# Relational graph convolution with gated residual, layer normalisation and ternary projection

A Trainium2 kernel in raw Bass, and a series of changes to it. Each change is traced through the code, then its result is given.

The loops in `LOOPS` run 20 weight units over ten node tiles of 125 rows, and a gate phase with two more weight halves follows. Weights stream through the four slots of `w_stage`; the scalar engine makes `w_hi`, Pool makes `w_lo`, and the tensor engine forms each product from three matmuls into alternating `yb` banks. During the later units, edge messages that were gathered into `gslot` are scaled, split and matrix-multiplied with one-hot rows in `mb` banks, and the vector engine adds each finished pair into `agg`. The gate phase combines gate, `Rr`, `Xx` and `Zz` half by half, normalises the result into `Xn` and stores both, with `A`, `Xx`, `Zz` and `Xn` double-buffered. Each engine runs its own stream, and hand-written semaphore counts order all of them.

## The inputs

The reference program's inputs, by name, type and shape:

~~~text
x: float32 [1250, 1024]
src: int32 [20000]
dst: int32 [20000]
edge_type_8: int32 [20000]
L0_gnn_weight: float32 [8, 1024, 1024]
L0_gnn_root: float32 [1024, 1024]
L0_gnn_bias: float32 [1024]
L0_gnn_w_gate: float32 [2048, 1024]
L0_gnn_b_gate: float32 [1024]
L0_ffn_weight: float32 [1024, 1024]
L0_ffn_gamma: float32 [1024]
L0_ffn_beta: float32 [1024]
~~~

## The kernel

This version passes the check below. Parts that the changes do not touch are left out, as marked.

~~~python
import contextlib
from contextlib import ExitStack
import concourse.bass as bass
from concourse import mybir
F32, F32R = mybir.dt.float32, mybir.dt.float32r
F16, BF16, I32 = mybir.dt.float16, mybir.dt.bfloat16, mybir.dt.int32
ALU = mybir.AluOpType
ACT = mybir.ActivationFunctionType
AX = mybir.AxisListType
P = 128
N, D, R, E = 1250, 1024, 8, 20000
TP = 125
NT = N // TP
KT = D // P
H = 512
NH = D // H
EC = E // TP
PAIRS = (E + NT * (2 * P - 1)) // (2 * P)
CH = 2 * PAIRS
AHEAD = 4
GS = 2 * AHEAD
CHX = CH + GS
STG = 4
NB = 5
LN_EPS = 1e-5
MAGIC = 1.5 * 2.0 ** 23
assert PAIRS % AHEAD == 0 and EC % NB == 0
def build(nc, x, src, dst, etype, wall, bias, bgate, wffn, gamma, beta, out):
    ctx = ExitStack()
    with ctx:
        def sb(name, shape, dt):
            return ctx.enter_context(nc.sbuf_tensor(name, shape, dt))
        def sem(name):
            return ctx.enter_context(nc.semaphore(name))
        y_dram = [nc.dram_tensor(f"y_dram{j}", [R * N, H], F32, kind="Internal").ap() for j in range(NH)]
        rz_dram = nc.dram_tensor("rz_dram", [2 * NH * N, H], F32, kind="Internal").ap()
        agg_dram = nc.dram_tensor("agg_dram", [N, H], F32, kind="Internal").ap()
        inv_dram = nc.dram_tensor("inv_dram", [P * NT * R, 1], F32, kind="Internal").ap()
        tern_dram = nc.dram_tensor("tern_dram", [KT * P, D], BF16, kind="Internal").ap()
        y2_dram = nc.dram_tensor("y2_dram", [N, D], F32, kind="Internal").ap()
        xn_dram = nc.dram_tensor("xn_dram", [N, D], F32, kind="Internal").ap()
# ... lines 42 to 65 left out
        def bank(name):
            return ctx.enter_context(nc.psum_tensor(name, [P, H], F32))
# ... lines 68 to 74 left out
        MB = len(mb)
        big = agg[:, :, :].rearrange("p t c -> p (t c)")
        gbig = gath[:, :, :].rearrange("p s c -> p (s c)")
        T = [big[:, i * D:(i + 1) * D] for i in range(5)]
        G = [gbig[:, i * D:(i + 1) * D] for i in range(3)]
        EV = evict[:, :, :].rearrange("p s c -> p (s c)")
# ... lines 81 to 122 left out
        msg_hi_done = sem("msg_hi_done")
        msg_lo_done = sem("msg_lo_done")
        agg_mm = sem("agg_mm")
        agg_added = sem("agg_added")
        root_added = sem("root_added")
        ul_in = sem("ul_in")
        s_bg = sem("s_bg")
        up_in = sem("up_in")
        ur_out = sem("ur_out")
        w_kept = sem("w_kept")
        u_summed = sem("u_summed")
        a_in = [sem("a_in0"), sem("a_in1")]
        x_in = [sem("x_in0"), sem("x_in1")]
        z_in = [sem("z_in0"), sem("z_in1")]
# ... lines 137 to 172 left out
        OHW = NB * (P + 2 * CH + CH + TP + 3 + NT * R)
        def batch_slot(s):
            at, res = s * OHW, []
            for w in (P, 2 * CH, CH, TP + 3, NT * R):
                res.append(big16[:, at:at + NB * w].rearrange("p (c w) -> p c w", c=NB))
                at += NB * w
            return res
# ... lines 180 to 183 left out
        WS = w_stage[:, :, :].rearrange("p s c -> p (s c)")
        A = [G[0], G[1]]
# ... lines 186 to 191 left out
        E_ORDER = [NT - 2, NT - 1] + list(range(NT - 2))
# ... lines 193 to 195 left out
        XA = T + G + [X0, X1]
        TR_BEFORE = [(0, 1), (2,), (3, 4), (5, 6, 7), (8, 9)] + [()] * 5
        LN_GROUPS = ((0, 3), (3, NT))
# ... lines 199 to 206 left out
        gmx, qinv = smc(0), smc(1)
        outscale, gms = smc(2), smc(3)
        rows = lambda ap, t: ap[t * TP:(t + 1) * TP, :]
        rz_v = rz_dram.rearrange("(u n) c -> n u c", u=2 * NH)
        f = lambda ap: ap.bitcast(F32)
        pairs_b1 = [0] + [2 if m % 4 == 3 and m < 32 else 1 for m in range(1, 4 * NT - 3)] + [0] * 3
        pairs_c1 = [0] * 2 + [3, 2] * (NT - 1)
        pairs_c2 = [3, 2] * (NT - 2) + [3] + [0] * 3
        assert 2 * sum(pairs_b1) == PAIRS and sum(pairs_c1) + sum(pairs_c2) == PAIRS
        LOOPS = (
            (0, 1, 2, None, None),
            (2, 1, 2, None, None),
            (4, 2, 2, None, None),
            (8, 2, 4, pairs_b1, 0),
            (16, 1, 2, pairs_c1, 1), (18, 1, 2, pairs_c2, 1))
        ROOT_R = 17
        def stored(u):
            return (u - 1 if isinstance(u, int) and u > ROOT_R else u) * NT
        def loop(eng, iters):
            return eng.Fori(0, iters) if iters > 1 else contextlib.nullcontext(0)
        def sorts(n, s, m):
            return n == 2 and s * NT + m < EC // NB // 2
        block = ctx.enter_context(nc.Block())
        def with_pairs(n, s, m):
            pairs = LOOPS[n][3]
            if pairs is None:
                return []
            at = sum(pairs[:s * NT + m])
            return range(at, at + pairs[s * NT + m])
        def with_chunks(n, s, m):
            pairs = with_pairs(n, s, m)
            if not pairs:
                return []
            first, last = 2 * pairs[0], 2 * (pairs[-1] + 1)
            if LOOPS[n][4] == 1:
                if len(pairs) == 2:
                    first -= 1
                elif last < 2 * sum(LOOPS[n][3]):
                    last -= 1
            return range(first, last)
        def places(count):
            return PLACES.get(count, [KT - 1 - (count - 1 - q) * 6 // count for q in range(count)])
        PLACES = {5: (2, 3, 5, 6, 7)}
        def before(n):
            return sum(lp[1] * sum(lp[3]) for lp in LOOPS[:n] if lp[3] and lp[4] == LOOPS[n][4])
        def lo_half(dve, n0, t):
            for h in range(2):
                dve.wait_ge(tr_hi, n0 + h + 1)
                dst3 = (xt_lo[:, 4 * h:4 * h + 4, t * TP:(t + 1) * TP])
                hi3 = f(xt_hi[:, 4 * h:4 * h + 4, t * TP:(t + 1) * TP])
                dve.tensor_tensor(dst3, tb[h][:, 0:4 * TP].rearrange("p (k n) -> p k n", k=4), hi3,
                                  ALU.subtract).then_inc(tr_lo, 1)
        @block.sync
        def _(sp):
            def load_w(g, k):
                sp.dma_start(w_stage[:, k % STG, :], wall[g * P:(g + 1) * P, :]).then_inc(w_landed[k % STG], 16)
            for t in range(3):
                sp.dma_start(XA[t][0:TP, :], rows(x, t)).then_inc(s_x[t], 16)
                load_w(t, t)
            load_w(3, 3)
            for t in range(3, NT):
                sp.dma_start(XA[t][0:TP, :], rows(x, t)).then_inc(s_x[t], 16)
                if t < 3 + KT - STG:
                    k = t - 3 + STG
                    sp.wait_ge(w_lo_done, k - STG + 1)
                    load_w(k, k)
            for n, (first, iters, units, _, half) in enumerate(LOOPS):
                table, t0 = ((y_dram[0], 0), (y_dram[1], 8), (rz_dram, 16))[0 if first < 8 else 1 if first < 16 else 2]
                with loop(sp, iters) as i:
                    for s in range(units):
                        u = i * units + (first + s)
                        for m in range(NT):
                            if m < KT:
                                sp.wait_ge(w_lo_done, u * KT + (KT + m - STG + 1))
                                sp.dma_start(w_stage[:, m % STG, :], wall[bass.ds(u * (KT * P) + (KT + m) * P, P), :]
                                             ).then_inc(w_landed[m % STG], 16)
                            if n == 0 and s == 0 and m == 5:
                                sp.wait_ge(tr_lo, 2 * NT)
# ... lines 285 to 294 left out
                            if (n, s, m) == (5, 1, 8):
                                sp.wait_ge(agg_added, 2 * PAIRS + MB)
                                sp.dma_start(rz_dram[N:2 * N, :].rearrange("(t p) c -> p t c", p=TP), agg[0:TP, :, :]
                                             ).then_inc(ur_out, 16)
# ... lines 299 to 302 left out
            for k in range(KT):
                sp.wait_ge(w_lo_done, 21 * KT + k - STG + 1)
                load_w(21 * KT + k, k)
            def load_u(t):
                sp.dma_start(A[t % 2][0:TP, :].rearrange("p (u c) -> p u c", u=2), rz_v[t * TP:(t + 1) * TP, 0:2, :]
                             ).then_inc(a_in[t % 2], 16)
            sp.wait_ge(ur_out, 16)
            sp.wait_ge(w_lo_done, 22 * KT)
            for t in (2, 3):
                sp.dma_start(Xn[t % 2][0:TP, :].rearrange("p (u c) -> p u c", u=2), rz_v[t * TP:(t + 1) * TP, 0:2, :]
                             ).then_inc(up_in, 16)
            for t in range(NT + 2):
                s = t % 2
                if t < NT:
                    if t >= 2:
                        sp.wait_ge(base_ready, t - 1)
                        load_u(t)
                        sp.wait_ge(y2_ready, 2 * (t - 1))
                    elif t == 1:
                        sp.wait_ge(th_done, 2)
                        sp.wait_ge(tr_ready, 2 * NT + 4)
                    sp.dma_start(Xx[s][0:TP, :], rows(x, t)).then_inc(x_in[s], 16)
                if 2 <= t < NT:
                    sp.wait_ge(y2_ready, 2 * (t - 1))
                    sp.dma_start(rows(y2_dram, t - 2), Zz[s][0:TP, :]).then_inc(y2_out[s], 16)
                    sp.wait_ge(y2_out[s], 16 * (t // 2))
                    sp.wait_ge(n_ready, t - 1)
                if t < NT:
                    sp.dma_start(Zz[s][0:TP, :].rearrange("p (u c) -> p u c", u=2), rz_v[t * TP:(t + 1) * TP, 2:4, :]
                                 ).then_inc(z_in[s], 16)
                if 2 <= t < NT:
                    sp.wait_ge(xn_ready, t - 1)
                    sp.dma_start(rows(xn_dram, t - 2), Xn[s][0:TP, :]).then_inc(xn_out[s], 16)
            def load_y(v):
                if v >= 3:
                    sp.wait_ge(o_out[v % 3], 16 * (v // 3))
                sp.dma_start(Ze[v % 3][0:TP, :], rows(y2_dram, E_ORDER[v])).then_inc(ze_in[v % 3], 16)
            ternary = tern_dram.rearrange("(o p) c -> p o c", p=P)
            sp.wait_ge(base_ready, NT)
            sp.wait_ge(xl2_ready, NT)
            sp.dma_start(tern_w[1].rearrange("p o k c -> p o (k c)"), ternary[:, 4:8, :]).then_inc(s_tern, 16)
            sp.wait_ge(y2_ready, 2 * NT)
            for q in range(2):
                sp.wait_ge(y2_out[q], 16 * (NT // 2 - 1))
                sp.wait_ge(xn_out[q], 16 * (NT // 2 - 1))
            sp.dma_start(Xe[2][0:TP, :], rows(xn_dram, E_ORDER[2])).then_inc(xe_in[2], 16)
            sp.dma_start(tern_w[0].rearrange("p o k c -> p o (k c)"), ternary[:, 0:4, :]).then_inc(s_tern, 16)
            load_y(2)
# ... lines 351 to 358 left out
        def _(pe):
            def transpose_tile(src_tile, n0):
                for h in range(2):
                    if n0 + h >= 2:
                        pe.wait_ge(tr_lo, n0 + h - 1)
                    for q in range(4):
                        ins = pe.transpose(tb[h][:, q * TP:(q + 1) * TP],
                                           src_tile[0:TP, (4 * h + q) * P:(4 * h + q + 1) * P], ident[0:TP, 0:TP])
                    ins.then_inc(tr_ready, 1)
            def transpose_u(t):
                for h, part in enumerate((U_left[t][0:TP, :], agg[0:TP, t, :])):
                    pe.wait_ge(tr_lo, 2 * NT + 2 * t + h - 1)
                    for q in range(4):
                        ins = pe.transpose(tb[h][:, q * TP:(q + 1) * TP], part[:, q * P:(q + 1) * P], ident[0:TP, 0:TP])
                    ins.then_inc(tr_ready, 1)
            def ranks():
                w2 = 2 * EC
                pe.wait_ge(s_const, 7)
                pe.wait_ge(oh_tile, 1)
                for q in range(NT // 2):
                    for n, tri, m in ((2 * q, ones_b, P), (2 * q + 1, low_tri, TP)):
                        if n >= 2:
                            pe.wait_ge(rank_used, n - 1)
                        pe.matmul(ab[n % 2][0:m, 0:w2], tri[:, 0:m], oh_t[:, q * w2:(q + 1) * w2], start=True, stop=True
                                  ).then_inc(rank_ready, 1)
            def chunk(c, e, pair, b):
                pe.wait_ge(msg_lo_done, c + 1)
                if e == 0:
                    pe.wait_ge(agg_added, pair + 1)
                pe.matmul(mb[b][0:TP, :], onehot[:, e, 0:TP], msg_hi[:, e, :], start=e == 0, stop=False)
                pe.matmul(mb[b][0:TP, :], onehot[:, e, 0:TP], msg_lo[:, e, :], start=False, stop=e == 1
                          ).then_inc(agg_mm, 1)
            def sort_batch(b, s):
                ohl, rhs, _, ohlow, oh80 = batches[s]
                pe.wait_ge(oh_ready, b + 1)
                for c in range(NB):
                    end = c == NB - 1
                    pe.matmul(perm_b[:, 0:2 * CH], ohl[:, c, :], rhs[:, c, :], start=False, stop=end, skip_group_check=True)
                    ins = pe.matmul(cnt_b[0:TP, 0:NT * R], ohlow[:, c, 0:TP], oh80[:, c, :], start=False, stop=end,
                                    skip_group_check=True)
                ins.then_inc(oh_used, 1)
            def products(bank_j, s, k, m):
                xh, xl = xt_hi[:, k, m * TP:(m + 1) * TP], xt_lo[:, k, m * TP:(m + 1) * TP]
                o = bank_j[0:TP, :]
                pe.matmul(o, xh, w_hi[:, s, k, :], start=k == 0, stop=False)
                pe.matmul(o, xh, w_lo[:, s, k, :], start=False, stop=False)
                return pe.matmul(o, xl, w_hi[:, s, k, :], start=False, stop=k == KT - 1)
            pe.wait_ge(s_const, 5)
            for n, (first, iters, units, pairs, half) in enumerate(LOOPS):
                with loop(pe, iters) as i:
                    for s in range(units):
                        for m in range(NT):
                            u = i * units + (first + s)
                            if n == 0 and s == 0:
                                for t in TR_BEFORE[m]:
                                    pe.wait_ge(xl_ready, t + 1)
                                    transpose_tile(XA[t], 2 * t)
                                pe.wait_ge(tr_lo, 2 * (m + 1))
                            todo = [(i * (2 * sum(pairs)) + (2 * before(n) + c + half * CH), c % 2,
                                     i * sum(pairs) + (before(n) + c // 2 + half * PAIRS), (before(n) + c // 2) % MB)
                                    for c in with_chunks(n, s, m)]
                            if (n, s) == (4, 1) and m >= 2:
                                pe.wait_ge(root_added, m - 1)
                            elif (n, s) == (5, 0) and m < 2:
                                pe.wait_ge(root_added, NT - 1 + m)
                            else:
                                pe.wait_ge(y_free, stored(u) + (m + 1))
                            gaps = {}
                            for q in range(len(todo)):
                                gaps.setdefault(places(len(todo))[q], []).append(todo[q])
                            for k in range(KT):
                                if m == 0:
                                    pe.wait_ge(w_lo_done, u * KT + (k + 1))
                                ins = products(yb[m % 2], s % 2, k, m)
                                if k == KT - 1:
                                    ins.then_inc(y_ready, 1)
                                for c in gaps.get(k, []):
                                    chunk(*c)
# ... lines 437 to 452 left out
                            if (n, s) == (5, 1) and m in (7, 8):
                                pe.wait_ge(ul_in, 32)
                                pe.wait_ge(agg_added, 2 * PAIRS + MB)
                                transpose_u(m - 7)
            def gate(t, j):
                pe.wait_ge(tr_lo, 2 * NT + 2 * (t + 1))
                if t >= 2:
                    pe.wait_ge(gate_taken, 2 * (t - 2) + j + 1)
                for k in range(KT):
                    if t == 0:
                        pe.wait_ge(w_lo_done, (20 + j) * KT + k + 1)
                    ins = products(gb[t % 2][j], j, k, t)
                ins.then_inc(gate_ready[j], 1)
            def transpose_a(t):
                if t < 4:
                    pe.wait_ge(up_in, 32)
                else:
                    pe.wait_ge(a_in[t % 2], 16 * (t // 2))
                transpose_tile((Xn if t < 4 else A)[t % 2], 2 * NT + 2 * t)
            pe.wait_ge(y_free, stored(20) + 2)
            for t, j in ((0, 0), (1, 0), (0, 1), (1, 1)):
                gate(t, j)
            transpose_a(2)
            transpose_a(3)
            for t in range(2, NT):
                gate(t, 0)
                if 2 < t < NT - 1:
                    transpose_a(t + 1)
                gate(t, 1)
            def transpose_q(t):
                pe.wait_ge(q_ready, t + 1)
                if t >= 2:
                    pe.wait_ge(qt_done, t - 1)
                else:
                    pe.wait_ge(tr_lo, 4 * NT)
                tbb = tb[t % 2][:, :].bitcast(BF16)
                for k in range(KT):
                    ins = pe.transpose(tbb[:, k * P:k * P + TP], Qb[t % 3][0:TP, k * P:(k + 1) * P], ident_b[0:TP, 0:TP])
                ins.then_inc(qt_ready, 1)
# ... lines 492 to 507 left out
        def _(act):
            def tr_half(n, t, h):
                act.wait_ge(tr_ready, n + 1)
                act.activation(xt_hi[:, 4 * h:4 * h + 4, t * TP:(t + 1) * TP],
                               tb[h][:, 0:4 * TP].rearrange("p (k n) -> p k n", k=4), ACT.Copy).then_inc(tr_hi, 1)
            def w_split_hi(landed, s, k):
                act.wait_ge(w_landed[k % STG], landed)
                act.activation(w_hi[:, s, k, :], w_stage[:, k % STG, :], ACT.Copy).then_inc(w_hi_done, 1)
            act.sem_inc(y_free, 2)
            for k in range(KT // 2):
                w_split_hi(16, 0, k)
            def sqrt_group(g):
                t0, t1 = LN_GROUPS[g]
                act.wait_ge(sd_ready, g + 1)
                act.activation(mv[0:TP, t0:t1, 1], mv[0:TP, t0:t1, 1], ACT.Sqrt).then_inc(sd_done, 1)
# ... lines 523 to 525 left out
            for n, (first, iters, units, pairs, half) in enumerate(LOOPS):
                with loop(act, iters) as i:
                    for s in range(units):
                        u = i * units + (first + s)
                        for m in range(NT):
                            if n == 0 and s == 0 and m < NT // 2:
                                for t in TR_BEFORE[m]:
                                    for h in range(2):
                                        tr_half(2 * t + h, t, h)
                                if m == 0:
                                    sqrt_group(1)
                            def next_weights():
                                if 1 <= m <= KT:
                                    k = m - 1
                                    if k == 0 and first + s > 0:
                                        act.wait_ge(y_ready, u * NT)
                                    w_split_hi(u * 32 + 16 * (2 + k // STG + 1), (s + 1) % 2, k)
                            if not with_pairs(n, s, m):
                                next_weights()
                            for p in with_pairs(n, s, m):
                                q = before(n) + p
                                for e in range(2):
                                    s6 = 2 * (q % AHEAD) + e
                                    landed = i * (16 * sum(pairs) // AHEAD) + 16 * (q // AHEAD + 1)
                                    act.wait_ge(g_landed[s6], landed + 16 * half * CHX // GS)
                                    if half == 0:
                                        act.wait_ge(gw_landed[s6], landed)
                                        scale = w_slot[:, s6, :]
                                    else:
                                        scale = w_all[:, bass.ds(i * (2 * sum(pairs)) + (2 * q + e), 1)]
                                    act.wait_ge(agg_mm, i * (2 * sum(pairs)) + (2 * q + e + half * CH + 1))
                                    act.activation(msg_hi[:, e, :], gslot[s6], ACT.Copy, scale=scale).then_inc(msg_hi_done, 1)
                                if p == with_pairs(n, s, m)[0]:
                                    next_weights()
                            if (n, s) != (4, 1):
                                act.wait_ge(y_ready, u * NT + (m + 1))
                                if n > 0 or s > 0 or m > 1:
                                    act.wait_ge(y_stored[m % 2], stored(u) * 8 + 16 * (m // 2))
                                act.activation(evict[0:TP, m % 2, :], yb[m % 2][0:TP, :], ACT.Copy).then_inc(y_free, 1)
                            if (n, s) == (5, 1) and m in (7, 8):
                                for h in range(2):
                                    tr_half(2 * NT + 2 * (m - 7) + h, m - 7, h)
                            if n == 1 and s == 1 and m < KT:
                                act.wait_ge(tern_t, m + 1)
                                if m >= 2:
                                    act.wait_ge(tern_st[m % 2], 16 * (m // 2))
                                act.activation(tern_out[m % 2], tb[m % 2][:, :].bitcast(BF16), ACT.Copy
                                               ).then_inc(tern_c, 1)
            act.wait_ge(y_ready, 20 * NT)
            for k in range(KT):
                w_split_hi(16 * (21 * 2 + k // STG + 1), 1, k)
            def tanh(t):
                s = t % 2
                if t >= 2:
                    act.wait_ge(y2_ready, 2 * (t - 1))
                    act.wait_ge(a_in[s], 16 * (t // 2))
                    act.activation(Rr[s][0:TP, :], A[s][0:TP, :], ACT.Tanh).then_inc(th_done, 1)
                else:
                    act.wait_ge(ur_out, 16)
                    for h, part in enumerate((U_left[t][0:TP, :], agg[0:TP, t, :])):
                        ins = act.activation(Rr[s][0:TP, h * H:(h + 1) * H], part, ACT.Tanh)
                    ins.then_inc(th_done, 1)
                act.wait_ge(th_done, t + 1)
                act.wait_ge(x_in[s], 16 * (t // 2 + 1))
                act.wait_ge(s_nm, 1)
                act.activation(A[s][0:TP, :], Xx[s][0:TP, :], ACT.Identity, bias=nmean[0:TP, t:t + 1],
                               scale=mv[0:TP, t, 1:2]).then_inc(xl2_ready, 1)
            for t in range(2):
                tanh(t)
            for t in (2, 3):
                for h in range(2):
                    tr_half(2 * NT + 2 * t + h, t, h)
            for t in range(NT):
                act.wait_ge(sd_ready, t + 3)
                act.activation(sm[0:TP, 0:1], sm[0:TP, 0:1], ACT.Sqrt).then_inc(sd_done, 1)
                if t + 2 < NT:
                    if t >= 2:
                        for h in range(2):
                            tr_half(2 * NT + 2 * (t + 2) + h, t + 2, h)
                    tanh(t + 2)
            for t in range(NT):
                act.wait_ge(qt_ready, t + 1)
                if t >= 2:
                    act.wait_ge(f_ready, 2 * (t - 1))
                act.activation(qT[t % 2], tb[t % 2][:, :].bitcast(BF16).rearrange("p (k n) -> p k n", k=KT)[:, :, 0:TP],
# ... lines 611 to 615 left out
        def _(dve):
            steps = [0]
            def done(ins):
                steps[0] += 1
                ins.then_inc(s_dve, 1)
                dve.wait_ge(s_dve, steps[0])
            dve.sem_inc(agg_added, MB)
            def row_stats(tile, mean_var, wait=True):
                for h in range(2):
                    done(dve.bn_stats(stats[0:TP, h, :], tile[:, h * H:(h + 1) * H]))
                done(dve.bn_aggr(mean_var, stats[0:TP, 0:2, :].rearrange("p a b -> p (a b)")))
            def normalise(t):
                dve.tensor_scalar(XA[t][0:TP, :], XA[t][0:TP, :], mv[0:TP, t, 0:1], mv[0:TP, t, 1:2], ALU.subtract, ALU.mult
                                  ).then_inc(xl_ready, 1)
# ... lines 630 to 708 left out
            done(dve.tensor_copy(tile_i[0:1, :], ca[0:1, :].rearrange("o (c e) -> o c e", e=2)[:, :, 0]))
            dve.tensor_scalar(low_s[:, :], ca, float(R), None, ALU.mult).then_inc(scratch_free, 1)
            dve.wait_ge(part_out, 1)
            done(dve.tensor_scalar(thr, psums[:, 0:1], 1.0 / (D * D), None, ALU.mult))
# ... lines 713 to 729 left out
            def bc(ap, w):
                return ap.unsqueeze(2).to_broadcast([TP, NB, w])
            def io(w):
                return iota[0:TP, 0:w].unsqueeze(1).to_broadcast([TP, NB, w])
            with dve.Fori(0, 2) as i:
                for b20 in range(EC // NB // 2):
# ... lines 736 to 738 left out
                    dve.wait_ge(oh_used, b + 1)
                    dve.tensor_tensor(eq, io(CH), bc(cols(pcf), CH), ALU.is_equal).then_inc(eq_ready, 1)
                    dve.tensor_tensor(ohl, io(P), bc(cols(plf), P), ALU.is_equal)
                    dve.tensor_tensor(ohlow, io(P), bc(cols(lowf), P), ALU.is_equal)
                    dve.tensor_tensor(oh80, io(NT * R), bc(cols(k80), NT * R), ALU.is_equal)
                    dve.wait_ge(eq_ready, b + 1)
                    dve.tensor_tensor(rhs[:, :, 0:CH], eq, bc(cols(srcf), CH), ALU.mult)
                    dve.tensor_tensor(rhs[:, :, CH:2 * CH], eq, bc(cols(bfld), CH), ALU.mult).then_inc(oh_ready, 1)
            dve.wait_ge(oh_used, EC // NB + 2)
            sv = big[:, 0:4 * CH].rearrange("p (a c) -> p a c", a=4)
# ... lines 749 to 764 left out
            done(dve.tensor_tensor(idx_all[:, 1, 0:CH], sv[:, 1, :], low_s[:, 0:CH], ALU.add))
            dve.tensor_copy(low_s[:, 0:CH], low).then_inc(idx_ready, 1)
            def split(c, at, half):
                e, s6, n = at % 2, at % GS, c + half * CH
                factor = w_slot[:, s6, :] if half == 0 else w_all[:, bass.ds(c, 1)]
                dve.wait_ge(agg_mm, n + 1)
                dve.tensor_scalar(onehot[:, e, 0:TP], iota[:, 0:TP], low_s[:, bass.ds(c, 1)], None, ALU.is_equal)
                dve.wait_ge(msg_hi_done, n + 1)
                dve.scalar_tensor_tensor(msg_lo[:, e, :], gslot[s6], factor, f(msg_hi[:, e, :]),
                                         ALU.mult, ALU.subtract).then_inc(msg_lo_done, 1)
                if half == 0:
                    dve.tensor_copy(w_all[:, bass.ds(c, 1)], w_slot[:, s6, :]).then_inc(w_kept, 1)
            def add(p, at, half):
                v = dve.value_load(tile_i[0:1, bass.ds(p, 1)], min_val=0, max_val=NT - 1)
                dve.wait_ge(agg_mm, 2 * p + (2 * half * PAIRS + 4))
                dve.wait_ge(agg_added, p + (half * PAIRS + MB))
                acc = agg[0:TP, bass.ds(v, 1), :]
                dve.tensor_tensor(acc, acc, mb[at % MB][0:TP, :].unsqueeze(1), ALU.add).then_inc(agg_added, 1)
            def edges(first, last, half):
                def step(p, at):
                    for e in range(2):
                        split(2 * p + (2 + e), 2 * at + 2 + e, half)
                    add(p, at, half)
                n = (last - first - (last == PAIRS)) // AHEAD
                if n > 1:
                    with dve.Fori(0, n) as i:
                        for j in range(AHEAD):
                            step(i * AHEAD + (first + j), first + j)
                    first += n * AHEAD
                for p in range(first, last):
                    if p + 1 < PAIRS:
                        step(p, p)
                    else:
                        add(p, p, half)
            dve.wait_ge(idx_ready, 2)
            for half in range(NH):
# ... lines 801 to 808 left out
                for m in range(NT):
                    edges(at, at + pairs_c1[NT + m], 1)
                    at += pairs_c1[NT + m]
                    dve.wait_ge(y_ready, ROOT_R * NT + m + 1)
                    dve.wait_ge(agg_added, PAIRS + at + MB)
                    dve.tensor_tensor(agg[0:TP, m, :], yb[m % 2][0:TP, :], agg[0:TP, m, :], ALU.add).then_inc(root_added, 1)
                    dve.wait_ge(root_added, m + 1)
                edges(at, PAIRS, 1)
            done(dve.tensor_tensor(nmean[0:TP, :], mv[0:TP, :, 0], mv[0:TP, :, 1], ALU.mult))
            dve.tensor_scalar(nmean[0:TP, :], nmean[0:TP, :], -1.0, None, ALU.mult).then_inc(s_nm, 1)
            for t in range(4):
                lo_half(dve, 2 * NT + 2 * t, t)
            mvt = sm[0:TP, 2:4]
            for t in range(NT):
                s = t % 2
                r, xx, z, xn = (b[s][0:TP, :] for b in (Rr, Xx, Zz, Xn))
                dve.wait_ge(base_ready, t + 1)
                for j in range(NH):
                    zj, rj, xj = (b[:, j * H:(j + 1) * H] for b in (z, r, xx))
                    dve.wait_ge(gate_ready[j], t + 1)
                    dve.tensor_tensor(zj, gb[t % 2][j][0:TP, :], zj, ALU.add).then_inc(gate_taken, 1)
                    dve.wait_ge(gate_taken, 2 * t + j + 1)
                    done(dve.tensor_tensor(zj, zj, rj, ALU.mult))
                    dve.tensor_tensor(zj, zj, xj, ALU.add).then_inc(y2_ready, 1)
                    dve.wait_ge(y2_ready, 2 * t + j + 1)
                    done(dve.bn_stats(stats[0:TP, j, :], zj))
                done(dve.bn_aggr(mvt, stats[0:TP, 0:2, :].rearrange("p a b -> p (a b)")))
                done(dve.tensor_scalar(sm[0:TP, 1:2], mvt[:, 1:2], LN_EPS, LN_EPS, ALU.add, ALU.mult))
                dve.tensor_tensor(sm[0:TP, 0:1], sm[0:TP, 1:2], mvt[:, 1:2], ALU.add).then_inc(sd_ready, 1)
                if t >= 2:
                    dve.wait_ge(xn_out[s], 16 * (t // 2))
                else:
                    dve.wait_ge(s_bc, 32)
                    dve.wait_ge(tr_ready, 2 * NT + 8)
                dve.scalar_tensor_tensor(xn, z, mvt[:, 0:1], X0[0:TP, :], ALU.subtract, ALU.mult).then_inc(n_ready, 1)
                dve.wait_ge(sd_done, t + 3)
                done(dve.reciprocal(sm[0:TP, 0:1], sm[0:TP, 0:1]))
                dve.wait_ge(n_ready, t + 1)
                dve.scalar_tensor_tensor(xn, xn, sm[0:TP, 0:1], X1[0:TP, :], ALU.mult, ALU.add).then_inc(xn_ready, 1)
                dve.wait_ge(xn_ready, t + 1)
                dve.tensor_reduce(amax[0:TP, t:t + 1], xn, AX.X, ALU.max, apply_absolute_value=True).then_inc(xn_maxed, 1)
                if 2 <= t < NT - 2:
                    lo_half(dve, 2 * NT + 2 * (t + 2), t + 2)
            dve.wait_ge(xn_maxed, NT)
            dve.tensor_reduce(gmx[0:TP, :], amax[0:TP, :], AX.X, ALU.max).then_inc(gm_in, 1)
            dve.wait_ge(part_out, 2)
            done(dve.tensor_scalar(tot_n, psums[:, 1:2], 1.0, None, ALU.max))
            done(dve.reciprocal(tot_n, tot_n))
            done(dve.tensor_tensor(alpha, psums[:, 0:1], tot_n, ALU.mult))
# ... lines 858 to 882 left out
        def _(pool):
# ... lines 884 to 894 left out
            def w_split_lo(done_hi, s, k):
                pool.wait_ge(w_hi_done, done_hi)
                pool.tensor_tensor(w_lo[:, s, k, :], w_stage[:, k % STG, :], f(w_hi[:, s, k, :]), ALU.subtract
                                   ).then_inc(w_lo_done, 1)
            for k in range(KT):
                w_split_lo(k + 1, 0, k)
            def triangles():
                pool.wait_ge(tr_lo, 2 * NT)
                pool.memset(ones_b, 1.0)
                pool.memset(low_tri, 1.0).then_inc(s_const, 1)
                pool.wait_ge(s_const, 6)
                pool.affine_select(out=low_tri, in_=low_tri, compare_op=ALU.is_gt, fill=0.0, base=0,
                                   pattern=[[1, 128]], channel_multiplier=-1).then_inc(s_const, 1)
            def load_ffn(o):
                if o >= 2:
                    pool.wait_ge(wf_used, o - 1)
                if o >= KT:
                    pool.wait_ge(scratch_free, 1)
                pool.dma_start(T[o % 2], wffn[(o % KT) * P:(o % KT + 1) * P, :]).then_inc(s_wf[o % 2], 16)
            def part_sum(n):
                pool.wait_ge(part_in, n + 1)
                pool.partition_all_reduce(psums[:, 0:2], both, P, bass.bass_isa.ReduceOp.add).then_inc(part_out, 1)
# ... lines 917 to 929 left out
            def set_agg(half):
                pool.dma_start(agg[0:TP, :, :], bias[half * H:(half + 1) * H].unsqueeze(0).unsqueeze(0).to_broadcast([TP, NT, H])
                               ).then_inc(agg_set, 16)
            for n, (first, iters, units, pairs, half) in enumerate(LOOPS):
# ... lines 934 to 939 left out
                if n == 4:
                    pool.wait_ge(agg_added, PAIRS + MB)
                    pool.dma_start(agg_dram.rearrange("(t p) c -> p t c", p=TP), agg[0:TP, :, :]).then_inc(agg_out, 16)
                    pool.wait_ge(agg_out, 16)
                    set_agg(1)
                    pool.wait_ge(w_kept, CH)
                    for q in range(GS):
                        pool.wait_ge(g_landed[q], 16 * CHX // GS)
# ... lines 948 to 953 left out
                with loop(pool, iters) as i:
                    for s in range(units):
                        u = i * units + (first + s)
                        for m in range(NT):
                            for p in with_pairs(n, s, m):
                                q = before(n) + p
                                if half == 1 and q + AHEAD >= PAIRS:
                                    continue
                                pool.wait_ge(msg_lo_done, i * (2 * sum(pairs)) + (2 * (q + 1) + half * CH))
                                if half == 0:
                                    pool.wait_ge(w_kept, i * (2 * sum(pairs)) + 2 * (q + 1))
                                gather_pair(i * sum(pairs) + (q + AHEAD), q % AHEAD, half)
                            if 1 <= m <= KT:
# ... lines 967 to 981 left out
                            if n == 1 and (s, m) == (1, NT - 1):
                                part_sum(1)
            for k in range(KT):
                w_split_lo(21 * KT + k + 1, 1, k)
            for q in range(2):
                pool.wait_ge(y_stored[q], 8 * stored(20))
            pool.dma_start(EV[0:TP, :], bgate.unsqueeze(0).to_broadcast([TP, D])).then_inc(s_bg, 16)
            pool.wait_ge(agg_added, 2 * PAIRS + MB)
            pool.wait_ge(th_done, 2)
            pool.wait_ge(tr_ready, 2 * NT + 4)
            for ap, dest in ((gamma, X0), (beta, X1)):
                pool.dma_start(dest[0:TP, :], ap.unsqueeze(0).to_broadcast([TP, D])).then_inc(s_bc, 16)
            pool.wait_ge(s_bg, 16)
            for t in range(NT):
                s = t % 2
                a, xx, r, z = (b[s][0:TP, :] for b in (A, Xx, Rr, Zz))
                pool.wait_ge(xl2_ready, t + 1)
                pool.tensor_tensor(r, r, a, ALU.subtract)
                pool.tensor_tensor(xx, xx, a, ALU.add)
                pool.wait_ge(z_in[s], 16 * (t // 2 + 1))
                pool.tensor_tensor(z, z, EV[0:TP, :], ALU.add).then_inc(base_ready, 1)
            pool.wait_ge(gm_in, 1)
            pool.partition_all_reduce(gms[0:TP, :], gmx[0:TP, :], TP, bass.bass_isa.ReduceOp.max).then_inc(gm_out, 1)
def kernel(**inputs):
# ... lines 1006 to 1020 left out
    args = [nc.dram_tensor(f"in_{k}", v.shape, mybir.dt.from_np(v.dtype), kind="ExternalInput").ap()
            for k, v in arrays.items()]
    args.append(nc.dram_tensor("out_y", (N, D), F32, kind="ExternalOutput").ap())
# ... lines 1024 to 1027 left out
~~~

## The check

Each version is built for the chip and then run in the instruction-level simulator with its race detector on. The run must end, and the outputs must be finite and agree with the reference within bounds. A version can fail by a data race (a PSUM bank conflict among them), a semaphore race, a deadlock, NaN or inf, wrong values, a read of memory that it has not written, or a refusal by the build. The simulator fills memory that was never written with NaN and refuses most reads of bytes that still belong to an earlier tile.

## Change 1, to the kernel above

~~~diff
--- before.py
+++ after.py
@@ -559,6 +559,8 @@
                                     next_weights()
                             if (n, s) != (4, 1):
                                 act.wait_ge(y_ready, u * NT + (m + 1))
+                                if n == 0 and s == 0 and m == 0:
+                                    act.wait_ge(w_lo_done, 4)
                                 if n > 0 or s > 0 or m > 1:
                                     act.wait_ge(y_stored[m % 2], stored(u) * 8 + 16 * (m // 2))
                                 act.activation(evict[0:TP, m % 2, :], yb[m % 2][0:TP, :], ACT.Copy).then_inc(y_free, 1)
@@ -573,7 +575,7 @@
                                                ).then_inc(tern_c, 1)
             act.wait_ge(y_ready, 20 * NT)
             for k in range(KT):
-                w_split_hi(16 * (21 * 2 + k // STG + 1), 1, k)
+                w_split_hi(16 * (20 * 2 + k // STG + 1), 1, k)
             def tanh(t):
                 s = t % 2
                 if t >= 2:
@@ -582,6 +584,7 @@
                     act.activation(Rr[s][0:TP, :], A[s][0:TP, :], ACT.Tanh).then_inc(th_done, 1)
                 else:
                     act.wait_ge(ur_out, 16)
+                    act.wait_ge(tr_ready, 2 * NT + 8)
                     for h, part in enumerate((U_left[t][0:TP, :], agg[0:TP, t, :])):
                         ins = act.activation(Rr[s][0:TP, h * H:(h + 1) * H], part, ACT.Tanh)
                     ins.then_inc(th_done, 1)
~~~

The change adds a `w_lo_done` wait before the first `evict` copy, lowers the `w_landed` count awaited by the last `w_split_hi` loop, and adds a `tr_ready` wait before the first two `tanh` tiles. Two things are to be checked: whether each `w_stage` slot holds its new weights when that `w_split_hi` reads it, and whether `tr_ready` can reach `2 * NT + 8` before those `tanh` calls run.

Number the weight groups g, with slot g % 4; the load of group g brings that slot's `w_landed` to 16 * (g // 4 + 1). The last loads, `load_w(21 * KT + k, k)`, are groups 168 to 175, so group 168 brings slot 0 to 688. The changed wait asks slot 0 for 656 at k = 0 and 672 at k = 4, which groups 160 and 164 already supplied. Both reads can run before group 168 lands. That load waits only for `w_lo_done` 165, while the two reads count as `w_hi_done` 169 and 173. Nothing orders the overwrite of `w_stage` slot 0 against them.

`tr_ready` is 24 after `transpose_u(1)` and 26 after `transpose_a(2)`. `transpose_a(3)` waits for `tr_lo` 25, `lo_half` for `tr_hi` 25, and that `tr_half` stands behind the two `tanh` calls, which now want 28. This circle is a deadlock, but the slot conflict is met first: the splits precede `tanh`, and the loads do not depend on it.

Verdict: it fails with a data race.

Result: the version failed with a data race.

~~~text
RaceCondition: Single-core race (core 0)
WRITE(w_stage) without proper synchronization with prior op READ(w_stage) which is Activation instruction #749, but this WRITE is only synchronized with Activation instructions through #744. The current op is SDMA packets on HWDGE queue of SP (qSPDynamicHW) engines 0,1,2,3,4,5,6,7,8,9,10,11,12,13,14,15 (#382 on engine 0).
Prior Instruction I-10183 : ACT Activation wait:S[w_landed0]>=672 out=[dt.float32r@w_hi_set+6144:[[8192, 128], [1, 512]]] in=[dt.float32@w_stage_set:[[2048, 128], [1, 512]], 0, 1, 0] func=ActivationFunctionType.Copy  update:S[w_hi_done]++1
[cut]
~~~

## Change 2, to the kernel above

~~~diff
--- before.py
+++ after.py
@@ -317,13 +317,13 @@
                     if t >= 2:
                         sp.wait_ge(base_ready, t - 1)
                         load_u(t)
-                        sp.wait_ge(y2_ready, 2 * (t - 1))
+                        sp.wait_ge(y2_ready, t - 1)
                     elif t == 1:
                         sp.wait_ge(th_done, 2)
                         sp.wait_ge(tr_ready, 2 * NT + 4)
                     sp.dma_start(Xx[s][0:TP, :], rows(x, t)).then_inc(x_in[s], 16)
                 if 2 <= t < NT:
-                    sp.wait_ge(y2_ready, 2 * (t - 1))
+                    sp.wait_ge(y2_ready, t - 1)
                     sp.dma_start(rows(y2_dram, t - 2), Zz[s][0:TP, :]).then_inc(y2_out[s], 16)
                     sp.wait_ge(y2_out[s], 16 * (t // 2))
                     sp.wait_ge(n_ready, t - 1)
@@ -341,7 +341,7 @@
             sp.wait_ge(base_ready, NT)
             sp.wait_ge(xl2_ready, NT)
             sp.dma_start(tern_w[1].rearrange("p o k c -> p o (k c)"), ternary[:, 4:8, :]).then_inc(s_tern, 16)
-            sp.wait_ge(y2_ready, 2 * NT)
+            sp.wait_ge(y2_ready, NT)
             for q in range(2):
                 sp.wait_ge(y2_out[q], 16 * (NT // 2 - 1))
                 sp.wait_ge(xn_out[q], 16 * (NT // 2 - 1))
~~~

The change halves the `y2_ready` counts that the sync queue awaits before it reloads `Xx`, stores `Zz` to `y2_dram`, and starts the final loads. Two things are to be checked: whether both halves of `Xx[s]` have been read before the next tile's load overwrites it, and whether both halves of `Zz[s]` are final before the store to `y2_dram` reads them.

`dve.tensor_tensor(zj, zj, xj, ALU.add).then_inc(y2_ready, 1)` stands inside `for j in range(NH)`, so `y2_ready` rises twice per tile and tile 0 is complete at 2. At t = 2 the sync queue now waits for 1, which covers columns 0 to 511 only. It then loads tile 2 over the whole of `Xx[0]`, although the j = 1 pass of tile 0 has yet to read columns 512 to 1023.

The second wait is again 1, and the store to `y2_dram` reads all 1024 columns of `Zz[0]`. The j = 1 pass waits for `gate_ready[1]`, and the tensor engine issues `gate(0, 0)` and `gate(1, 0)` before `gate(0, 1)`. When that count arrives, the add of `gb[t % 2][j]` writes the right half of `Zz[0]`, and no line makes it wait for `y2_out[0]`. The store's read and this write are unordered. The conflict on `Zz[0]` is met before the one on `Xx[0]`, because the gate add opens the pass and `xj` is read two instructions later.

Verdict: it fails with a data race.

Result: the version failed with a data race.

~~~text
RaceCondition: Single-core race (core 0)
WRITE(agg) without proper synchronization with prior op READ(agg) that updates y2_out0 to 16, but this WRITE only waited on y2_out0 >= 0. The prior op is SDMA packets on HWDGE queue of SP (qSPDynamicHW) engines 0,1,2,3,4 (#398 on engine 0).
Prior Instruction I-1546 :  SP DMACopy wait:S[y2_ready]>=1 out=[dt.float32@y2_dram_set:[[1024, 125], [1, 1024]]] in=[dt.float32@agg_set+3072:[[5120, 125], [1, 1024]]] queue=qSPDynamicHW mode=Copy oob_is_err=True cce_op=AluOpType.bypass single_packet=False ant_dge_precooked=True  update:S[y2_out0]+=16
Current Instruction I-13208 : DVE TensorTensor wait:S[gate_ready1]>=1 out=[dt.float32@agg_set+3584:[[5120, 125], [1, 512]]] in=[dt.float32@yb1_set:[[512, 125], [1, 512]], dt.float32@agg_set+3584:[[5120, 125], [1, 512]]] op=AluOpType.add  update:S[gate_taken]++1
~~~

## Change 3, to the kernel above

~~~diff
--- before.py
+++ after.py
@@ -210,7 +210,7 @@
         rz_v = rz_dram.rearrange("(u n) c -> n u c", u=2 * NH)
         f = lambda ap: ap.bitcast(F32)
         pairs_b1 = [0] + [2 if m % 4 == 3 and m < 32 else 1 for m in range(1, 4 * NT - 3)] + [0] * 3
-        pairs_c1 = [0] * 2 + [3, 2] * (NT - 1)
+        pairs_c1 = [0] * 2 + [2, 3] * (NT - 1)
         pairs_c2 = [3, 2] * (NT - 2) + [3] + [0] * 3
         assert 2 * sum(pairs_b1) == PAIRS and sum(pairs_c1) + sum(pairs_c2) == PAIRS
         LOOPS = (
@@ -233,20 +233,6 @@
                 return []
             at = sum(pairs[:s * NT + m])
             return range(at, at + pairs[s * NT + m])
-        def with_chunks(n, s, m):
-            pairs = with_pairs(n, s, m)
-            if not pairs:
-                return []
-            first, last = 2 * pairs[0], 2 * (pairs[-1] + 1)
-            if LOOPS[n][4] == 1:
-                if len(pairs) == 2:
-                    first -= 1
-                elif last < 2 * sum(LOOPS[n][3]):
-                    last -= 1
-            return range(first, last)
-        def places(count):
-            return PLACES.get(count, [KT - 1 - (count - 1 - q) * 6 // count for q in range(count)])
-        PLACES = {5: (2, 3, 5, 6, 7)}
         def before(n):
             return sum(lp[1] * sum(lp[3]) for lp in LOOPS[:n] if lp[3] and lp[4] == LOOPS[n][4])
         def lo_half(dve, n0, t):
@@ -414,9 +400,9 @@
                                     pe.wait_ge(xl_ready, t + 1)
                                     transpose_tile(XA[t], 2 * t)
                                 pe.wait_ge(tr_lo, 2 * (m + 1))
-                            todo = [(i * (2 * sum(pairs)) + (2 * before(n) + c + half * CH), c % 2,
-                                     i * sum(pairs) + (before(n) + c // 2 + half * PAIRS), (before(n) + c // 2) % MB)
-                                    for c in with_chunks(n, s, m)]
+                            todo = [(i * (2 * sum(pairs)) + (2 * (before(n) + p) + e + half * CH), e,
+                                     i * sum(pairs) + (before(n) + p + half * PAIRS), (before(n) + p) % MB)
+                                    for p in with_pairs(n, s, m) for e in range(2)]
                             if (n, s) == (4, 1) and m >= 2:
                                 pe.wait_ge(root_added, m - 1)
                             elif (n, s) == (5, 0) and m < 2:
@@ -425,7 +411,7 @@
                                 pe.wait_ge(y_free, stored(u) + (m + 1))
                             gaps = {}
                             for q in range(len(todo)):
-                                gaps.setdefault(places(len(todo))[q], []).append(todo[q])
+                                gaps.setdefault(KT - 1 - (len(todo) - 1 - q) * 8 // len(todo), []).append(todo[q])
                             for k in range(KT):
                                 if m == 0:
                                     pe.wait_ge(w_lo_done, u * KT + (k + 1))
@@ -534,14 +520,11 @@
                                         tr_half(2 * t + h, t, h)
                                 if m == 0:
                                     sqrt_group(1)
-                            def next_weights():
-                                if 1 <= m <= KT:
-                                    k = m - 1
-                                    if k == 0 and first + s > 0:
-                                        act.wait_ge(y_ready, u * NT)
-                                    w_split_hi(u * 32 + 16 * (2 + k // STG + 1), (s + 1) % 2, k)
-                            if not with_pairs(n, s, m):
-                                next_weights()
+                            if 1 <= m <= KT:
+                                k = m - 1
+                                if k == 0 and first + s > 0:
+                                    act.wait_ge(y_ready, u * NT)
+                                w_split_hi(u * 32 + 16 * (2 + k // STG + 1), (s + 1) % 2, k)
                             for p in with_pairs(n, s, m):
                                 q = before(n) + p
                                 for e in range(2):
@@ -555,8 +538,6 @@
                                         scale = w_all[:, bass.ds(i * (2 * sum(pairs)) + (2 * q + e), 1)]
                                     act.wait_ge(agg_mm, i * (2 * sum(pairs)) + (2 * q + e + half * CH + 1))
                                     act.activation(msg_hi[:, e, :], gslot[s6], ACT.Copy, scale=scale).then_inc(msg_hi_done, 1)
-                                if p == with_pairs(n, s, m)[0]:
-                                    next_weights()
                             if (n, s) != (4, 1):
                                 act.wait_ge(y_ready, u * NT + (m + 1))
                                 if n > 0 or s > 0 or m > 1:
~~~

The change swaps the alternation in `pairs_c1`, issues both chunks of a pair within one tile at new gaps, and moves the next unit's `w_split_hi` ahead of the messages. Two things are to be checked: whether the waits on `msg_lo_done`, `agg_mm`, `agg_added` and `root_added` can all be met in the new order, and whether `w_hi` slots are free when `w_split_hi` writes them.

Chunk numbers, `e` and the `MB` bank per pair are unchanged. The new gaps are k = 1, 3, 5, 7 for four chunks and 1, 2, 3, 5, 6, 7 for six, so chunk order holds. `add` waits for `agg_mm` 2p + 4 after chunks 2p and 2p + 1, an offset of two; message n, at n + 1, thus needs chunk n - 2. `step` splits pair p + 1 before `add(p)`, so bank reuse never waits ahead of its messages. The tens of `pairs_c1`, for units 16 and 17, still sum to 20 and 25. Closing tile m in unit 17 needs messages of tile m + 1, which the scalar engine issues without evicting. The tensor engine awaits root add m only at tile m + 2. Every wait points to earlier work.

Unit u fills `w_hi` slot `(s + 1) % 2`, last read by unit u - 1. The k = 0 split waits for `y_ready` `u * NT`, raised by that unit's last product matmul; matmuls complete in program order (the Trainium skill, "TensorE: Matmul & The Clock Gate"). Later splits follow it. The load that a split awaits needs the `w_lo` of the group four before it and what stands ahead of the load on the sync queue, all of it work of earlier tiles, so placing the split ahead of its tile's messages closes no circle.

Verdict: it passes the check.

Result: the version passed the check.
